# A change to a kernel

A Trainium2 kernel in Tile for eight cores. Each change is traced through the code before it is run; then its result is given, and at the end why.

## The inputs

From the reference program:

~~~python
kernel_name = 'mk_flamingo_gated_d2_seqx_r4_bf2016'
~~~

The reference program's inputs, by name, type and shape, before any split over the cores:

~~~text
x: bfloat16 [16, 256, 256]
ctx_1024: bfloat16 [16, 77, 256]
mask_BxSxS2_ff0: bfloat16 [16, 256, 77]
g_xattn: bfloat16 [2]
g_ffn: bfloat16 [2]
L0_xattn_w_q: bfloat16 [256, 256]
L0_xattn_b_q: bfloat16 [256]
L0_xattn_w_kv: bfloat16 [256, 512]
L0_xattn_b_kv: bfloat16 [512]
L0_xattn_w_out: bfloat16 [256, 256]
L0_xattn_b_out: bfloat16 [256]
L0_ffn_w1: bfloat16 [8, 256, 1024]
L0_ffn_b1: bfloat16 [8, 1024]
L0_ffn_w2: bfloat16 [8, 1024, 256]
L0_ffn_b2: bfloat16 [8, 256]
L0_ffn_wr: bfloat16 [256, 8]
L0_ffn_br: bfloat16 [8]
L1_xattn_wq_kernel: bfloat16 [256, 256]
L1_xattn_wq_bias: bfloat16 [256]
L1_xattn_wk_kernel: bfloat16 [256, 256]
L1_xattn_wk_bias: bfloat16 [256]
L1_xattn_wv_kernel: bfloat16 [256, 256]
L1_xattn_wv_bias: bfloat16 [256]
L1_ffn_Wg: bfloat16 [256, 8]
L1_ffn_bg: bfloat16 [8]
L1_ffn_W1: bfloat16 [8, 256, 256]
L1_ffn_b1: bfloat16 [8, 256]
L1_ffn_W2: bfloat16 [8, 256, 256]
L1_ffn_b2: bfloat16 [8, 256]
~~~

## The kernel

This version passes the check below.

~~~python
import numpy as np
import concourse.bass as bass
import concourse.tile as tile
from concourse import mybir
from concourse.libnrt import PhysicalAddress, get_dma_mask_from_physical, logical_to_physical_core_id
F32 = mybir.dt.float32
BF = mybir.dt.bfloat16
F16 = mybir.dt.float16
I32 = mybir.dt.int32
U32 = mybir.dt.uint32
AF = mybir.ActivationFunctionType
OP = mybir.AluOpType
AX = mybir.AxisListType
ET = mybir.EngineType
ALL = ("core_a", "core_b", "hbm")
Z = 77
E = 8
def input_shard_spec():
    return {
        "x": (ALL, None, None),
        "ctx_1024": (ALL, None, None),
        "mask_BxSxS2_ff0": (ALL, None, None),
    }
def _bf(a):
    import ml_dtypes
    return np.ascontiguousarray(a).astype(ml_dtypes.bfloat16)
def _consts():
    p = np.arange(128)
    ident = np.eye(128)
    ones = np.ones((128, 128))
    tri = (p[:, None] < p[None, :]).astype(np.float64)
    onerow = np.zeros((128, 128))
    onerow[0] = 1
    hm0 = np.zeros((128, 6))
    hm1 = np.zeros((128, 3))
    for c in range(96):
        hm0[c, c // 16] = 1
        hm1[c, c // 32] = 1
    big = -1e12
    m_sz = np.where(np.arange(Z)[None, :] >= p[:, None], big, 0.0)
    m_zs = np.zeros((128, 128))
    m_zs[:Z] = np.where(np.arange(Z)[:, None] >= p[None, :], big, 0.0)
    parts = (("ident", ident), ("onerow", onerow), ("orow", np.tile(onerow, (1, 2))), ("hm0", hm0), ("hm1", hm1), ("_", np.zeros((128, 1))), ("m_sz", m_sz), ("_2", np.zeros((128, 1))), ("m_zs", m_zs), ("ones", ones), ("tri", tri))
    cb = np.concatenate([v for _, v in parts], axis=1)
    off = {}
    o = 0
    for nme, v in parts:
        off[nme] = (o, v.shape[1])
        o += v.shape[1]
    kr = np.zeros((2, 16, 3, 6, 2, Z))
    for h in range(16):
        kr[0, h, h // 6, h % 6] = 1
    for h in range(8):
        kr[1, h, h // 3, h % 3] = 1
    cf = np.zeros((128, 16), np.float32)
    cf[:, 0:8] = np.arange(8)[None, :]
    for c in range(4):
        cf[:, 8 + c] = p + 128 * c
    hmx = np.repeat(hm0[:96], 2 * Z, axis=1)
    return _bf(cb), off, _bf(kr), cf, np.tile(np.arange(512, dtype=np.float16)[None, :], (128, 1)), _bf(hmx)
def kernel(tc, ins, outs, dbg=None):
    nc = tc.nc
    cb_np, cof, kr_np, cf_np, io_np, hmx_np = _consts()
    d_cb = nc.inline_tensor(cb_np, name="c_cb")
    d_kr = nc.inline_tensor(kr_np, name="c_kr")
    d_cf = nc.inline_tensor(cf_np, name="c_cf")
    d_io = nc.inline_tensor(io_np, name="c_io")
    d_hmx = nc.inline_tensor(hmx_np, name="c_hmx")
    out = outs[0]
    with tc.sbuf_pool(name="cst", bufs=1) as cst, tc.sbuf_pool(name="wk", bufs=1) as wk, tc.psum_pool(name="ps", bufs=1) as ps:
        def big(shape=(128, 1024)):
            return ps.tile(list(shape), F32, name="big", tag="big", bufs=2)
        def sm(shape=(128, 512), dt=F32):
            return ps.tile(list(shape), dt, name="sm", tag="sm", bufs=2)
        def acc(shape=(128, 512), dt=F32):
            return ps.tile(list(shape), dt, name="acc", tag="acc", bufs=2)
        RB1, RB2 = 0, 64
        rr = "(k p) f -> p k f"
        x = cst.tile([128, 4, 256], BF, name="x")
        nhalf = cst.tile([128, 2], F32, name="nhalf")
        rw = cst.tile([128, 4 * 288 + 3 * 256 + 16], BF, name="rw")
        wz = cst.tile([128, 128], BF, name="wz")
        nc.vector.memset(wz[:], 1.0)
        nc.vector.memset(rw[:, 0:576], 0.0)
        nc.vector.memset(nhalf[:], -0.5)
        xv = ins["x"][:, :, :].rearrange("b (t p) f -> p (b t) f", p=128)
        nc.sync.dma_start(out=x[:], in_=xv)
        cb = cst.tile([128, cb_np.shape[1]], BF, name="cb")
        nc.scalar.dma_start(out=cb[:], in_=d_cb[:, :])
        wqp = [cst.tile([128, 2, 288], BF, name=f"wqp{i}") for i in range(2)]
        wkp = [cst.tile([128, 2, 288], BF, name=f"wkp{i}") for i in range(2)]
        wv = [cst.tile([128, 2, 256], BF, name=f"wv{i}") for i in range(2)]
        rows = cst.tile([128, 128], BF, name="rows")
        bqk = [rw[:, j * 288:(j + 1) * 288] for j in range(4)]
        bvb = [rw[:, 1152 + j * 256:1408 + j * 256] for j in range(2)]
        bo = rw[:, 1664:1920]
        brt = [rw[:, 1920 + j * 8:1928 + j * 8] for j in range(2)]
        for i in range(2):
            nc.vector.memset(wqp[i][:, :, 256:288], 0.0)
            nc.vector.memset(wkp[i][:, :, 256:288], 0.0)
        nc.vector.memset(rw[:, 576:1936], 0.0)
        nc.vector.memset(rows[:], 0.0)
        ctx = cst.tile([Z, 2, 256], BF, name="ctx")
        nc.sync.dma_start(out=ctx[:], in_=ins["ctx_1024"][:, :, :].rearrange("b z f -> z b f"))
        nc.gpsimd.dma_start(out=wkp[0][:, :, 0:256], in_=ins["L0_xattn_w_kv"][:, 0:256].rearrange(rr, p=128))
        nc.gpsimd.dma_start(out=wqp[0][:, :, 0:256], in_=ins["L0_xattn_w_q"][:, :].rearrange(rr, p=128))
        def brow(eng, ap, dst):
            eng.dma_start(out=dst[0:1, 0:256], in_=ap.unsqueeze(0))
        brow(nc.sync, ins["L0_xattn_b_kv"][0:256], bqk[1])
        hmx = cst.tile([96, 6, 2 * Z], BF, name="hmx")
        nc.scalar.dma_start(out=hmx[:], in_=d_hmx[:, :].rearrange("p (j z) -> p j z", j=6))
        brow(nc.sync, ins["L0_xattn_b_q"][:], bqk[0])
        nc.scalar.dma_start(out=wv[0][:], in_=ins["L0_xattn_w_kv"][:, 256:512].rearrange(rr, p=128))
        kbd = [cst.tile([112, 3, 6 if i == 0 else 3, 2, Z], BF, name=f"kbd{i}") for i in range(2)]
        nc.sync.dma_start(out=kbd[0][96:112], in_=d_kr[0])
        brow(nc.scalar, ins["L0_xattn_b_kv"][256:512], bvb[0])
        nc.scalar.dma_start(out=wkp[1][:, :, 0:256], in_=ins["L1_xattn_wk_kernel"][:, :].rearrange(rr, p=128))
        nc.scalar.dma_start(out=wv[1][:], in_=ins["L1_xattn_wv_kernel"][:, :].rearrange(rr, p=128))
        brow(nc.sync, ins["L1_xattn_wk_bias"][:], bqk[3])
        brow(nc.sync, ins["L1_xattn_wv_bias"][:], bvb[1])
        msk = cst.tile([128, 4, Z], BF, name="msk")
        nc.sync.dma_start(out=msk[:], in_=ins["mask_BxSxS2_ff0"][:, :, :].rearrange("b (t p) z -> p (b t) z", p=128))
        wout = cst.tile([128, 2, 256], BF, name="wout")
        nc.sync.dma_start(out=wout[:], in_=ins["L0_xattn_w_out"][:, :].rearrange(rr, p=128))
        brow(nc.sync, ins["L0_xattn_b_out"][:], bo)
        gg = cst.tile([128, 4], BF, name="gg")
        nc.sync.dma_start(out=gg[:, 0:2], in_=ins["g_xattn"][:].partition_broadcast(128))
        nc.sync.dma_start(out=gg[:, 2:4], in_=ins["g_ffn"][:].partition_broadcast(128))
        cf = cst.tile([128, 16], F32, name="cf")
        nc.sync.dma_start(out=cf[:], in_=d_cf[:, :])
        def c(name):
            o, w = cof[name]
            return cb[:, o:o + w]
        ident = c("ident")
        w1 = [cst.tile([128, 2, 1024], BF, name=f"w1_{e}", tag=f"wa{e}") for e in range(E)]
        w2 = [cst.tile([128, 8, 256], BF, name=f"w2_{e}") for e in range(E)]
        wrt = [cst.tile([128, 2, 8], BF, name=f"wrt{i}") for i in range(2)]
        io = cst.tile([128, 512], F16, name="io")
        v1 = cst.tile([128, E, 2, 256], BF, name="v1")
        v2 = cst.tile([128, E, 2, 256], BF, name="v2")
        b2w = cst.tile([128, 256], BF, name="b2w")
        selT = cst.tile([128, 4, 128], BF, name="selT")
        yE_all = cst.tile([128, 4, 2, 512], BF, name="yE")
        yE4 = [yE_all[:, e] for e in range(4)]
        yE = yE4 + yE4
        xE4 = [cst.tile([128, 2, 512], BF, name=f"xE{e}") for e in range(4)]
        xE = xE4 + xE4
        xs = cst.tile([128, 2, 1024], BF, name="xs")
        ys = cst.tile([128, 2, 1024], BF, name="ys")
        def late_loads():
            nc.sync.dma_start(out=rows[RB1:RB1 + 64, :], in_=ins["L0_ffn_b1"][:, :].rearrange("e (i c) -> (e i) c", c=128))
            nc.sync.dma_start(out=rows[80:96, :], in_=ins["L1_ffn_b1"][:, :].rearrange("e (i c) -> (e i) c", c=128))
            nc.sync.dma_start(out=rows[RB2:RB2 + 16, :], in_=ins["L0_ffn_b2"][:, :].rearrange("e (i c) -> (e i) c", c=128))
            brow(nc.sync, ins["L1_xattn_wq_bias"][:], bqk[2])
            nc.sync.dma_start(out=wrt[0][:], in_=ins["L0_ffn_wr"][:, :].rearrange(rr, p=128))
            nc.sync.dma_start(out=brt[0][0:1, :], in_=ins["L0_ffn_br"][:].unsqueeze(0))
            nc.sync.dma_start(out=io[:], in_=d_io[:, :])
            nc.sync.dma_start(out=wqp[1][:, :, 0:256], in_=ins["L1_xattn_wq_kernel"][:, :].rearrange(rr, p=128))
            nc.sync.dma_start(out=kbd[1][96:112], in_=d_kr[1, :, :, 0:3])
            for e in range(E):
                nc.sync.dma_start(out=w1[e][:], in_=ins["L0_ffn_w1"][e].rearrange(rr, p=128))
                nc.sync.dma_start(out=w2[e][:], in_=ins["L0_ffn_w2"][e].rearrange(rr, p=128))
            nc.sync.dma_start(out=wrt[1][:], in_=ins["L1_ffn_Wg"][:, :].rearrange(rr, p=128))
            nc.sync.dma_start(out=brt[1][0:1, :], in_=ins["L1_ffn_bg"][:].unsqueeze(0))
            nc.sync.dma_start(out=v1[:], in_=ins["L1_ffn_W1"][:, :, :].rearrange("e (k p) f -> p e k f", p=128))
            nc.sync.dma_start(out=v2[:], in_=ins["L1_ffn_W2"][:, :, :].rearrange("e (k p) f -> p e k f", p=128))
        def late_fills(after):
            for buf, w in ((yE_all[:].rearrange("p e k n -> p (e k n)"), 4096), (xs[:, 0, 512:1024], 512), (xs[:, 1, 512:1024], 512), (selT[:].rearrange("p t s -> p (t s)"), 512), (b2w[:], 256)):
                n = w // 256
                v = buf.rearrange("p (n w) -> p n w", n=n)
                nc.gpsimd.tensor_copy(v[:, :, 0:1], after.unsqueeze(1).broadcast_to([128, n, 1]))
                for j in range(n):
                    nc.gpsimd.memset(v[:, j, :], 0.0)
            nc.sync.dma_start(out=b2w[0:8, :], in_=ins["L1_ffn_b2"][:, :])
        wt = cst.tile([128, 2], F32, name="wt")
        nc.scalar.activation(wt[:, 0:1], nhalf[:, 0:1], AF.Exp)
        tg = cst.tile([128, 4], F32, name="tg")
        nc.gpsimd.memset(kbd[1][0:96].rearrange("p g j b z -> p (g j b z)"), 0.0)
        bTb = cst.tile([128, 64], F32, name="bTb")
        def bias_cols2():
            pT = sm([128, 128])
            nc.tensor.matmul(pT[:, 0:96], lhsT=rows[:], rhs=ident[:, 0:96], start=True, stop=True)
            nc.vector.tensor_copy(bTb[:, 0:16], pT[:, 64:80])
            nc.vector.tensor_copy(bTb[:, 48:64], pT[:, 80:96])
            nc.vector.tensor_copy(bTb[:, 16:48].rearrange("p (a c) -> p a c", c=2), pT[:, 0:64].rearrange("p (a c) -> p a c", c=4)[:, :, 2:4])
        def warm(n, rhs, lhs=None):
            pw = acc()
            for _ in range(n):
                nc.tensor.matmul(pw[:, 0:rhs.shape[1]], lhsT=ident if lhs is None else lhs, rhs=rhs, start=True, stop=True, skip_group_check=True)
        def warm_table(fn, src):
            nc.scalar.activation(wt[0:src.shape[0], 0:1], src, fn)
        inv = float(1.0 / np.sqrt(32.0))
        ctxT = cst.tile([128, 2, 2, Z], BF, name="ctxT")
        warm(36, wz[:], wz[:])
        for b in range(2):
            p = sm([128, 2, 128], BF)
            for k in range(2):
                nc.tensor.transpose(p[:, k, 0:Z], ctx[:, b, k * 128:(k + 1) * 128], ident[0:Z, 0:Z])
            nc.scalar.activation(ctxT[:, :, b, :], p[:, :, 0:Z], AF.Identity)
        va = [cst.tile([Z, 2, 16 if i == 0 else 8, 17 if i == 0 else 33], BF, name=f"va{i}") for i in range(2)]
        def prep_k(i, pool):
            kts = []
            d = 16 if i == 0 else 32
            hg = 96 // d
            for g in range(3):
                p = pool()
                for k in range(2):
                    nc.tensor.matmul(p[0:96, 0:2 * Z], lhsT=wkp[i][:, k, g * 96:(g + 1) * 96], rhs=ctxT[:, k, :, :].rearrange("p b z -> p (b z)"), start=k == 0, stop=False)
                nc.tensor.matmul(p[0:96, 0:2 * Z], lhsT=bqk[2 * i + 1][:, g * 96:(g + 1) * 96], rhs=c("orow")[:, 0:2 * Z], start=False, stop=True)
                nh = min(hg, 256 // d - g * hg)
                if i == 0:
                    kt = wk.tile([96, 2 * Z], BF, name="kt", bufs=3)
                    nc.scalar.activation(kt[:], p[0:96, 0:2 * Z], AF.Identity)
                    kts.append((kt, nh))
                else:
                    for j in range(nh):
                        nc.scalar.activation(kbd[i][32 * j:32 * j + 32, g, j].rearrange("p b z -> p (b z)"), p[32 * j:32 * j + 32, 0:2 * Z], AF.Identity)
            return kts
        def split_k(eng, kts, g):
            kt, nh = kts[g]
            eng.tensor_tensor(
                out=kbd[0][0:96, g, 0:nh].rearrange("p j b z -> p j (b z)"),
                in0=kt[:].unsqueeze(1).broadcast_to([96, nh, 2 * Z]), in1=hmx[:, 0:nh, :], op=OP.mult)
        def prep_v(i, pool):
            d = 16 if i == 0 else 32
            nc.gpsimd.memset(va[i][:, :, :, d:d + 1], 1.0)
            for b in range(2):
                p = pool()
                for k in range(2):
                    nc.tensor.matmul(p[0:Z, 0:256], lhsT=ctxT[:, k, b, :], rhs=wv[i][:, k, :], start=k == 0, stop=False)
                nc.tensor.matmul(p[0:Z, 0:256], lhsT=c("onerow")[:, 0:Z], rhs=bvb[i], start=False, stop=True)
                nc.scalar.activation(va[i][:, b, :, 0:d], p[0:Z, 0:256].rearrange("z (h d) -> z h d", d=d), AF.Identity, scale=1.0 if i == 0 else tg[0:Z, 1:2])
        def ln_stats(xin, b):
            mv = wk.tile([128, 2, 2], F32, name="mv", bufs=3)
            for t in range(2):
                st = wk.tile([128, 6], F32, name="st", bufs=4)
                nc.vector.bn_stats(st[:], xin[:, 2 * b + t, :])
                nc.vector.bn_aggr(mv[:, t, :], st[:])
            rs = wk.tile([128, 2], F32, name="rs", bufs=3)
            ve = wk.tile([128, 2], F32, name="ve", bufs=3)
            nc.vector.tensor_scalar(ve[:].unsqueeze(2), mv[:, :, 1:2], 1e-5, None, OP.add)
            nc.gpsimd.tensor_tensor(rs[:], ve[:], nhalf[:], OP.pow)
            return mv, rs
        def ln_norm(xin, b, xn, o, mv, rs):
            p = sm([128, 2, 256], BF)
            for t in range(2):
                nc.vector.tensor_scalar(xn[:, o + t, :], xin[:, 2 * b + t, :], mv[:, t, 0:1], rs[:, t:t + 1], OP.subtract, OP.mult)
                for k in range(2):
                    nc.tensor.transpose(p[:, k, t * 128:(t + 1) * 128], xn[:, o + t, k * 128:(k + 1) * 128], ident)
            return p
        def ln_out(p, xnT, o, dve):
            if dve:
                nc.vector.tensor_copy(xnT[:, :, o * 128:o * 128 + 256], p[:])
            else:
                nc.scalar.activation(xnT[:, :, o * 128:o * 128 + 256], p[:], AF.Identity)
        def ln_T(xin, b, xn, xnT, o, dve=False):
            mv, rs = ln_stats(xin, b)
            ln_out(ln_norm(xin, b, xn, o, mv, rs), xnT, o, dve)
            return rs
        lastp = {}
        def attention(i, xin, xout, b):
            H = 16 if i == 0 else 8
            d = 256 // H
            hg = 96 // d
            xn = wk.tile([128, 2, 256], BF, name="xa", bufs=2)
            xnT = wk.tile([128, 2, 256], BF, name="xaT", bufs=2)
            mv, rs = ln_stats(xin, b)
            yield "S"
            pT = ln_norm(xin, b, xn, 0, mv, rs)
            yield "N"
            ln_out(pT, xnT, 0, b == 1)
            yield "T"
            qa = wk.tile([112, 3, 256], BF, name="qa", bufs=2)
            for g in range(3):
                p = sm()
                for k in range(2):
                    nc.tensor.matmul(p[0:96, 0:256], lhsT=wqp[i][:, k, g * 96:(g + 1) * 96], rhs=xnT[:, k, :], start=k == 0, stop=False)
                nc.tensor.matmul(p[0:96, 0:256], lhsT=bqk[2 * i][:, g * 96:(g + 1) * 96], rhs=c("orow"), start=False, stop=True)
                nc.scalar.activation(qa[0:96, g, :], p[0:96, 0:256], AF.Identity, scale=1.0 if i == 0 else inv)
            yield "Q"
            nm = wk.tile([128, 2, 112], BF, name="nm", bufs=2)
            nc.gpsimd.memset(nm[:], 0.0)
            def scores(o, g, nh, tt):
                masked = i == 1 or tt == 0
                nc.tensor.matmul(o, lhsT=qa[0:96, g, tt * 128:(tt + 1) * 128], rhs=kbd[i][0:96, g, 0:nh, b, :], start=True, stop=not masked)
                if masked:
                    m = c("m_sz") if i == 0 else msk1[:, 2 * b + tt, :]
                    nc.tensor.matmul(o, lhsT=ident, rhs=m.unsqueeze(1).broadcast_to([128, nh, Z]), start=False, stop=True)
            n2 = H - 2 * hg
            if b == 0:
                for tt in range(2):
                    p = big((128, 2, 512))
                    for g in range(2):
                        scores(p[:, g, 0:hg * Z].rearrange("p (j z) -> p j z", z=Z), g, hg, tt)
                    nc.vector.tensor_reduce(nm[:, tt, 96:96 + 2 * hg].rearrange("p (g j) -> p g j", g=2), p[:, :, 0:hg * Z].rearrange("p g (j z) -> p g j z", z=Z), AX.X, OP.max, negate=True)
                yield "C"
                p = big((128, 2, 512))
                for tt in range(2):
                    scores(p[:, tt, 0:n2 * Z].rearrange("p (j z) -> p j z", z=Z), 2, n2, tt)
                nc.vector.tensor_reduce(nm[:, :, 96 + 2 * hg:96 + H], p[:, :, 0:n2 * Z].rearrange("p t (j z) -> p t j z", z=Z), AX.X, OP.max, negate=True)
            else:
                for tt in range(2):
                    for g in range(3):
                        nh = min(hg, H - g * hg)
                        p = acc()
                        o = p[:, 0:nh * Z].rearrange("p (j z) -> p j z", z=Z)
                        scores(o, g, nh, tt)
                        nc.vector.tensor_reduce(nm[:, tt, 96 + g * hg:96 + g * hg + nh], o, AX.X, OP.max, negate=True)
            yield "D"
            p = sm([128, 256], BF)
            for tt in range(2):
                nc.tensor.transpose(p[0:112, tt * 128:(tt + 1) * 128], nm[:, tt, :], ident)
            nmx = p[96:112, :].unsqueeze(1).broadcast_to([16, 3, 256])
            if b == 0:
                nc.scalar.activation(qa[96:112, :, :], nmx, AF.Identity)
            else:
                nc.vector.tensor_copy(qa[96:112, :, :], nmx)
            yield "M"
            pt = wk.tile([Z, H, 256], BF, name="pt", tag="pt", bufs=2)
            for h0 in range(0, H, 4):
                p = big()
                for j in range(4):
                    g, jj = divmod(h0 + j, hg)
                    o = p[0:Z, j * 256:(j + 1) * 256]
                    nc.tensor.matmul(o, lhsT=kbd[i][0:112, g, jj, b, :], rhs=qa[0:112, g, :], start=True, stop=False, skip_group_check=True)
                    if i == 0:
                        nc.tensor.matmul(o[:, 0:Z], lhsT=ident[0:Z, 0:Z], rhs=c("m_zs")[0:Z, 0:Z], start=False, stop=True, skip_group_check=True)
                    else:
                        nc.tensor.matmul(o, lhsT=ident[0:Z, 0:Z], rhs=mskT[:, b, :], start=False, stop=True, skip_group_check=True)
                nc.scalar.activation(pt[:, h0:h0 + 4, :].rearrange("z h s -> z (h s)"), p[0:Z, :], AF.Exp)
            lastp[i] = pt
            yield "E"
            ao = wk.tile([128, 2, 256], BF, name="ao", bufs=2)
            for tt in range(2):
                t = 2 * b + tt
                p = acc()
                pv = p[:, 0:H * (d + 1)].rearrange("p (h e) -> p h e", e=d + 1)
                for h in range(H):
                    nc.tensor.matmul(pv[:, h, :], lhsT=pt[:, h, tt * 128:(tt + 1) * 128], rhs=va[i][:, b, h, :], start=True, stop=True, skip_group_check=True)
                rc = wk.tile([128, 16], F32, name="rc", bufs=2)
                nc.vector.reciprocal(rc[:, 0:H].unsqueeze(2), pv[:, :, d:d + 1])
                if i == 0:
                    nc.vector.tensor_tensor(ao[:, tt, :].rearrange("p (h d) -> p h d", d=d), pv[:, :, 0:d], rc[:, 0:H].unsqueeze(2).broadcast_to([128, H, d]), OP.mult)
                else:
                    af = wk.tile([128, 256], F32, name="af", bufs=2)
                    nc.vector.tensor_tensor(af[:].rearrange("p (h d) -> p h d", d=d), pv[:, :, 0:d], rc[:, 0:H].unsqueeze(2).broadcast_to([128, H, d]), OP.mult)
                    nc.vector.tensor_tensor(xout[:, t, :], af[:], xin[:, t, :], OP.add)
            if i == 0:
                pp = sm([128, 2, 2, 128], BF)
                for tt in range(2):
                    for k in range(2):
                        nc.tensor.transpose(pp[:, tt, k, :], ao[:, tt, k * 128:(k + 1) * 128], ident)
                aoT = wk.tile([128, 2, 2, 128], BF, name="aoT", bufs=2)
                nc.vector.tensor_copy(aoT[:], pp[:])
                po = sm([128, 2, 256])
                for tt in range(2):
                    nc.tensor.matmul(po[:, tt, :], lhsT=c("onerow"), rhs=bo, start=True, stop=False, skip_group_check=True)
                    for k in range(2):
                        nc.tensor.matmul(po[:, tt, :], lhsT=aoT[:, tt, k, :], rhs=wout[:, k, :], start=False, stop=k == 1, skip_group_check=True)
                sl = slice(2 * b, 2 * b + 2)
                nc.vector.scalar_tensor_tensor(out=xout[:, sl, :], in0=po[:], scalar=tg[:, 0:1], in1=xin[:, sl, :], op0=OP.mult, op1=OP.add)
            yield "F"
        def route(i, b, xnT, m8, ix, o):
            pl = sm([128, 2, 8])
            for t in range(2):
                u = o + t
                for k in range(2):
                    nc.tensor.matmul(pl[:, t, :], lhsT=xnT[:, k, u * 128:(u + 1) * 128], rhs=wrt[i][:, k, :], start=k == 0, stop=False)
                nc.tensor.matmul(pl[:, t, :], lhsT=c("onerow"), rhs=brt[i], start=False, stop=True)
            for t in range(2):
                nc.vector.max(m8[:, 2 * b + t, :], pl[:, t, :])
                nc.vector.max_index(ix[:, 2 * b + t, :], m8[:, 2 * b + t, :], pl[:, t, :])
        def moe1(xin, xout, b):
            xn = wk.tile([128, 2, 256], BF, name="xa", bufs=2)
            xnT = wk.tile([128, 2, 256], BF, name="xaT", bufs=2)
            ln_T(xin, b, xn, xnT, 0)
            m8 = wk.tile([128, 4, 8], F32, name="m8", bufs=2)
            ix = wk.tile([128, 4, 8], U32, name="ix", bufs=2)
            route(1, b, xnT, m8, ix, 0)
            sl = slice(2 * b, 2 * b + 2)
            sel = wk.tile([128, 2, 8], BF, name="sel1", bufs=2)
            nc.vector.tensor_tensor(sel[:], cf[:, 0:8].unsqueeze(1).broadcast_to([128, 2, 8]), ix[:, sl, 0:1].broadcast_to([128, 2, 8]), OP.is_equal)
            yield
            p = sm([128, 2, 128], BF)
            for t in range(2):
                nc.tensor.transpose(p[0:8, t, :], sel[:, t, :], ident)
            nc.vector.tensor_copy(selT[0:8, sl, :], p[0:8, :, :])
            mk = wk.tile([128, E, 256], BF, name="mk", bufs=2)
            for e2 in range(E // 2):
                p = sm([128, 2, 256])
                for j in range(2):
                    for t in range(2):
                        e = 2 * e2 + j
                        nc.tensor.matmul(p[:, j, t * 128:(t + 1) * 128], lhsT=sel[:, t, e:e + 1].broadcast_to([128, 128]), rhs=ident, start=True, stop=True, skip_group_check=True)
                if e2 % 2:
                    nc.scalar.activation(mk[:, 2 * e2:2 * e2 + 2, :], p[:], AF.Identity)
                else:
                    nc.vector.tensor_copy(mk[:, 2 * e2:2 * e2 + 2, :], p[:])
            yield
            hE = wk.tile([128, E, 2, 256], BF, name="hE", tag="pt", bufs=2)
            for e2 in range(E // 2):
                ph = big((128, 2, 2, 256))
                for j in range(2):
                    e = 2 * e2 + j
                    for it in range(2):
                        for k in range(2):
                            nc.tensor.matmul(ph[:, j, it, :], lhsT=v1[:, e, k, it * 128:(it + 1) * 128], rhs=xnT[:, k, :], start=k == 0, stop=k == 1, skip_group_check=True)
                        nc.scalar.activation(hE[:, e, it, :], ph[:, j, it, :], AF.Gelu, bias=bTb[:, 48 + 2 * e + it:49 + 2 * e + it])
            yield
            y = acc([128, 2, 256])
            for t in range(2):
                nc.tensor.matmul(y[:, t, :], lhsT=selT[:, 2 * b + t, :], rhs=b2w[:], start=t == 0, stop=False, skip_group_check=True)
            for e in range(E):
                nc.vector.tensor_tensor(hE[:, e], hE[:, e], mk[:, e, :].unsqueeze(1).broadcast_to([128, 2, 256]), OP.mult)
                for t in range(2):
                    for it in range(2):
                        nc.tensor.matmul(y[:, t, :], lhsT=hE[:, e, it, t * 128:(t + 1) * 128], rhs=v2[:, e, it, :], start=False, stop=e == E - 1 and it == 1, skip_group_check=True)
            for t in range(2):
                nc.vector.scalar_tensor_tensor(out=xout[2 * b + t][:], in0=y[:, t, :], scalar=tg[:, 3:4], in1=xin[:, 2 * b + t, :], op0=OP.mult, op1=OP.add)
        def moe0_in(xin, b, st):
            if b == 0:
                st["xn"] = wk.tile([128, 4, 256], BF, name="xn", bufs=1)
                st["xnT"] = wk.tile([128, 2, 512], BF, name="xnT", bufs=2)
                st["m8"] = wk.tile([128, 4, 8], F32, name="m8", bufs=2)
                st["ix"] = wk.tile([128, 4, 8], U32, name="ix", bufs=2)
            st["rs"] = ln_T(xin, b, st["xn"], st["xnT"], 2 * b)[:, 0:1]
            route(0, b, st["xnT"], st["m8"], st["ix"], 2 * b)
        def moe0(xin, xout, stt):
            nit = 8
            xn, m8, ix = stt["xn"], stt["m8"], stt["ix"]
            sel = wk.tile([128, 4, 16], BF, name="sel", bufs=2)
            iob = cf[:, 0:8].unsqueeze(1).broadcast_to([128, 4, 8])
            ixb = ix[:, :, 0:1].broadcast_to([128, 4, 8])
            nc.vector.tensor_tensor(sel[:, :, 0:8], iob, ixb, OP.is_gt)
            nc.vector.tensor_tensor(sel[:, :, 8:16], iob, ixb, OP.is_equal)
            gs = wk.tile([128, 4], F32, name="gs", bufs=2)
            warm(14, sel[:].rearrange("p t e -> p (t e)"))
            pc = sm([128, 512])
            for t in range(4):
                nc.tensor.matmul(pc[:, 0:16], lhsT=c("ones"), rhs=sel[:, t, :], start=t == 0, stop=t == 3)
            cnt = wk.tile([128, 16], I32, name="cnt", bufs=2)
            nc.vector.tensor_copy(cnt[:, 0:8], pc[:, 0:8])
            nc.vector.tensor_scalar(cnt[:, 8:16], pc[:, 8:16], 1.0, None, OP.max)
            pr = sm([128, 4, 8])
            for t in range(4):
                nc.tensor.matmul(pr[:], lhsT=c("ones"), rhs=sel[:, t, 0:8].unsqueeze(1).broadcast_to([128, 4, 8]), start=t == 0, stop=False, skip_group_check=True)
            for t in range(3):
                nc.tensor.matmul(pr[:, t + 1:4, :], lhsT=c("ones"), rhs=sel[:, t, 8:16].unsqueeze(1).broadcast_to([128, 3 - t, 8]), start=False, stop=False, skip_group_check=True)
            nc.tensor.matmul(pr[:], lhsT=c("tri"), rhs=sel[:, :, 8:16], start=False, stop=True, skip_group_check=True)
            pos = wk.tile([128, 4, 8], F32, name="pos", bufs=2)
            nc.vector.tensor_tensor(pos[:], pr[:], sel[:, :, 8:16], OP.mult)
            slot = wk.tile([128, 4], F32, name="slot", bufs=2)
            nc.vector.tensor_reduce(slot[:], pos[:], AX.X, OP.add)
            sl16 = wk.tile([128, 4], F16, name="sl16", bufs=2)
            nc.vector.tensor_copy(sl16[:], slot[:])
            perm = wk.tile([128, 4, 512], BF, name="perm", tag="perm", bufs=1)
            for t in range(4):
                nc.vector.tensor_scalar(perm[:, t, :], io[:], slot[:, t:t + 1], None, OP.is_equal)
            gd = wk.tile([128, 4], F32, name="gd")
            nc.vector.tensor_tensor(gd[:].unsqueeze(2), m8[:, :, 1:2], m8[:, :, 0:1], OP.subtract)
            nc.scalar.activation(gd[:], gd[:], AF.Exp)
            warm_table(AF.Gelu, gd[:, 0:1])
            gi = wk.tile([128, 4], F32, name="gi")
            nc.vector.tensor_scalar(gi[:], gd[:], 1.0, None, OP.add)
            nc.vector.reciprocal(gi[:], gi[:])
            nc.vector.tensor_scalar(gs[:], gi[:], tg[:, 2:3], None, OP.mult)
            warm(8, perm[:, 0, 0:128])
            px = [sm(), sm()]
            for t in range(4):
                for k in range(2):
                    nc.tensor.matmul(px[k][:], lhsT=xn[:, t, k * 128:(k + 1) * 128], rhs=perm[:, t, :], start=t == 0, stop=t == 3)
            nc.vector.tensor_copy(xs[:, 0, 0:512], px[0][:])
            nc.scalar.activation(xs[:, 1, 0:512], px[1][:], AF.Identity)
            _, ov = nc.values_load_multi_w_load_instructions(cnt[0:1, 0:8], engines=(ET.DVE, ET.Pool), min_val=0, max_val=512, skip_runtime_bounds_check_because="prefix counts over 512 tokens")
            _, cv = nc.values_load_multi_w_load_instructions(cnt[0:1, 8:16], engines=(ET.PE, ET.Activation, ET.DVE), min_val=1, max_val=512, skip_runtime_bounds_check_because="counts over 512 tokens, clamped to 1 or more")
            def window(e):
                eng = nc.vector if e < 4 else nc.gpsimd
                eng.tensor_copy(xE[e][:], xs[:, :, bass.ds(ov[e], 512)])
            for e in range(1, 4):
                window(e)
            one = (1, 1)
            for e in range(0, E, 2):
                nc.tensor.move_shape([nc.tensor.shape_register(2 * e + j) for j in range(4)], [[(1 - j % 2, cv[e + j // 2]), one, one, one] for j in range(4)])
                nc.scalar.move_shape([nc.scalar.shape_register(2 * e + j) for j in range(4)], [[(1, cv[e + j // 2]), (512, 2) if j % 2 else one, one, one] for j in range(4)])
            for e in range(0, E, 4):
                nc.vector.move_shape([nc.vector.shape_register(e + j) for j in range(4)], [[(1, cv[e + j]), one, one, one] for j in range(4)])
            def up(e, hT):
                sp, sz = nc.tensor.shape_register(2 * e), nc.tensor.shape_register(2 * e + 1)
                sa, sa2 = nc.scalar.shape_register(2 * e), nc.scalar.shape_register(2 * e + 1)
                def mm(o, it, start):
                    for k in range(2):
                        nc.tensor.matmul(o.shape_from_register(sp), lhsT=w1[e][:, k, it * 128:(it + 1) * 128], rhs=(xE[e][:, k, :] if e else xs[:, k, 0:512]).shape_from_register(sp), start=start and k == 0, stop=k == 1)
                for i4 in range(0, nit, 4):
                    pb = big((128, 2, 512))
                    for j in range(2):
                        r = RB1 + e * nit + i4 + j
                        nc.tensor.matmul(pb[:, j, :].shape_from_register(sp), lhsT=rows[:], rhs=ident[:, r:r + 1].broadcast_to([128, 512]).shape_from_register(sz), start=True, stop=False)
                        mm(pb[:, j, :], i4 + j, False)
                    nc.scalar.activation(hT[:, i4:i4 + 2, :].shape_from_register(sa2), pb[:].shape_from_register(sa2), AF.Gelu)
                    yield
                    for j in (2, 3):
                        p1 = sm()
                        mm(p1[:], i4 + j, True)
                        nc.scalar.activation(hT[:, i4 + j, :].shape_from_register(sa), p1[:].shape_from_register(sa), AF.Gelu, bias=bTb[:, 14 + e * 4 + i4 // 2 + j:15 + e * 4 + i4 // 2 + j])
                        yield
            def down(e, hT):
                sp, sv = nc.tensor.shape_register(2 * e), nc.vector.shape_register(e)
                for f in range(2):
                    py = acc()
                    for it in range(nit):
                        nc.tensor.matmul(py[:].shape_from_register(sp), lhsT=w2[e][:, it, f * 128:(f + 1) * 128], rhs=hT[:, it, :].shape_from_register(sp), start=it == 0, stop=it == nit - 1)
                        if it == nit // 2 - 1:
                            yield
                    nc.vector.tensor_scalar((yE[e][:, f, :] if e else ys[:, f, 0:512]).shape_from_register(sv), py[:].shape_from_register(sv), bTb[:, e * 2 + f:e * 2 + f + 1], None, OP.add)
                    yield
                if e:
                    nc.vector.tensor_copy(ys[:, :, bass.ds(ov[e], 512)], yE[e])
                yield
            hTs = [wk.tile([128, nit, 512], BF, name="hT", tag="pt", bufs=2)]
            for _ in up(0, hTs[0]):
                pass
            p = acc()
            for t in range(4):
                nc.tensor.matmul(p[:, t * 128:(t + 1) * 128], lhsT=sl16[:, t:t + 1].broadcast_to([128, 128]), rhs=ident, start=True, stop=True, skip_group_check=True)
            slb = wk.tile([128, 512], F16, name="slb", bufs=1)
            nc.vector.tensor_copy(slb[:], p[:])
            permT = wk.tile([128, 4, 512], BF, name="permT", bufs=1)
            for q in range(4):
                nc.vector.tensor_scalar(permT[:, q, :], slb[:], cf[:, 8 + q:9 + q], None, OP.is_equal)
            for e in range(E):
                dn = down(e, hTs[e])
                if e + 1 < E:
                    if e + 4 < E:
                        window(e + 4)
                    hTs.append(wk.tile([128, nit, 512], BF, name="hT", tag="pt", bufs=2))
                    for j, _ in enumerate(up(e + 1, hTs[-1])):
                        if j:
                            next(dn, None)
                for _ in dn:
                    pass
            warm_table(AF.Exp, hTs[-1][:, nit - 1, 0:1])
            ysT = wk.tile([128, 4, 256], BF, name="ysT", tag="perm", bufs=1)
            for q2 in range(2):
                p = sm([128, 2, 2, 128], BF)
                for q in range(2):
                    for f in range(2):
                        cc = (2 * q2 + q) * 128
                        nc.tensor.transpose(p[:, q, f, :], ys[:, f, cc:cc + 128], ident)
                nc.scalar.activation(ysT[:, 2 * q2:2 * q2 + 2, :], p[:].rearrange("p q f c -> p q (f c)"), AF.Identity)
            for t in range(4):
                p = acc([128, 256])
                for q in range(4):
                    nc.tensor.matmul(p[:], lhsT=permT[:, q, t * 128:(t + 1) * 128], rhs=ysT[:, q, :], start=q == 0, stop=q == 3)
                nc.vector.scalar_tensor_tensor(out=xout[:, t, :], in0=p[:], scalar=gs[:, t:t + 1], in1=xin[:, t, :], op0=OP.mult, op1=OP.add)
            warm(50, ysT[:, 0, 0:128])
        def steps(*gens):
            for g in gens:
                next(g, None)
        def run(gens, text):
            for w in text.split():
                got = next(gens[int(w[0])])
                assert got == w[1:], (w, got)
        x1 = cst.tile([128, 4, 256], F32, name="x1", tag="xr", bufs=2)
        msk1 = cst.tile([128, 4, Z], BF, name="msk1")
        mskT = cst.tile([Z, 2, 256], BF, name="mskT")
        def prep_m():
            nc.gpsimd.tensor_scalar(msk1[:], msk[:], -1e9, None, OP.mult)
            for b in range(2):
                p = acc([128, 256], BF)
                for t in range(2):
                    nc.tensor.transpose(p[0:Z, t * 128:(t + 1) * 128], msk1[:, 2 * b + t, :], ident)
                nc.scalar.activation(mskT[:, b, :], p[0:Z, :], AF.Identity)
        ag = (attention(0, x, x1, 0), attention(0, x, x1, 1))
        with tc.manual_schedule(engines={ET.DVE, ET.Activation, ET.PE}):
            run(ag, "0S 1S")
            kts = prep_k(0, acc)
            run(ag, "0N 0T")
            split_k(nc.vector, kts, 0)
            split_k(nc.gpsimd, kts, 2)
            run(ag, "1N")
            split_k(nc.vector, kts, 1)
            run(ag, "1T 0Q 1Q 0C")
            nc.scalar.activation(tg[:], gg[:], AF.Tanh)
            prep_v(0, acc)
            run(ag, "0D")
            prep_k(1, acc)
            run(ag, "1D 0M 0E")
            prep_v(1, acc)
            prep_m()
            run(ag, "1M 1E")
        late_loads()
        run(ag, "0F 1F")
        st0 = {}
        moe0_in(x1, 0, st0)
        warm(14, st0["xnT"][:, 0, 0:128])
        moe0_in(x1, 1, st0)
        warm(8, st0["xn"][:, 2, 0:128])
        warm(10, st0["xnT"][:, 0, 256:384])
        late_fills(st0["rs"])
        if dbg is not None:
            nc.gpsimd.dma_start(out=dbg["x1"][:, :, :].rearrange("t p f -> p t f"), in_=x1[:])
        bias_cols2()
        x2 = cst.tile([128, 4, 256], F32, name="x2", tag="xr", bufs=2)
        moe0(x1, x2, st0)
        if dbg is not None:
            nc.gpsimd.dma_start(out=dbg["x2"][:, :, :].rearrange("t p f -> p t f"), in_=x2[:])
        x3 = cst.tile([128, 4, 256], F32, name="x3", tag="xr", bufs=2)
        mine = [cst.tile([128, 256], BF, name=f"mine{t}") for t in range(4)]
        every = [cst.tile([128, 7, 256], BF, name=f"every{t}", tag=f"wa{t}") for t in range(4)]
        with tc.collective(replica_groups=[list(range(8))], shared_outs=[v[:] for v in every], sems=4) as cc:
            ag = (attention(1, x2, x3, 0), attention(1, x2, x3, 1))
            m0, m1 = moe1(x3, mine, 0), moe1(x3, mine, 1)
            run(ag, "0S 0N 0T 1S 1N 1T 0Q 0C 0D 1Q 0M 0E 1D 1M 0F 1E")
            warm_table(AF.Gelu, lastp[1][0:Z, 7, 255:256])
            steps(m0, m0, m0)
            run(ag, "1F")
            steps(m1, m1, m1, m0, m1)
            if dbg is not None:
                nc.gpsimd.dma_start(out=dbg["x3"][:, :, :].rearrange("t p f -> p t f"), in_=x3[:])
            for arm in tc.SwitchCoreId([ET.Pool, ET.SP]):
                par = arm.node_id_4
                first = arm.logical - arm.logical % 8
                phys = [logical_to_physical_core_id(first % 128 + r, par, trn_type="TRN2") for r in range(8)]
                rank = arm.logical % 8
                if rank:
                    pa = PhysicalAddress.from_phys(phys[0], node_id=par)
                    for t in range(4):
                        cc.remote_dma(every[t][:, rank - 1, :], mine[t][:], remote_sem=cc.sems[t], pid=pa.pnc, routing_id=pa.rid, dma_engine_mask=get_dma_mask_from_physical(phys[rank], phys[0]))
                else:
                    cc.wait_entry_barrier(synchronizes=[v[:] for v in every])
                    inc = sum(bin(get_dma_mask_from_physical(phys[r], phys[0])).count("1") for r in range(1, 8))
                    ov = out[:, :, :].rearrange("(r b) (t p) f -> p r b t f", r=8, p=128)
                    for t in range(4):
                        nc.sync.dma_start(out=ov[:, 0, t // 2, t % 2, :], in_=mine[t][:])
                    for t in range(4):
                        cc.wait_inc(cc.sems[t], inc, acquire=[every[t][:]])
                        nc.sync.dma_start(out=ov[:, 1:8, t // 2, t % 2, :], in_=every[t][:])
~~~

## The check

Each version is built for the chip and then run in the instruction-level simulator with its race detector on. The run must end, and the outputs must be finite and agree with the reference within bounds. A version can fail by a data race, a semaphore race, a deadlock, NaN or inf, wrong values, a read of memory that it has not written, or a refusal by the build. The simulator fills memory that was never written with NaN and refuses most reads of bytes that still belong to an earlier tile. Tile gives a tile its slot at its first write; tiles of one tag take their slots in the order in which the code first writes them, while other ready work may be reordered; a deadlock over slots is found when the kernel is built. The race detector takes semaphore waits and drains, with what follows from them, as order. Queue order serves between TensorE's matmuls and transposes, except in the row-tile case below; on another engine it does not order a compute instruction's write after an earlier compute instruction's read, whatever the distance. It also counts as data races, when nothing orders them, two engines on one PSUM bank and 32-partition quadrant, reads included; two matmuls from different row tiles of one tiling mode into one bank and quadrant; and two Pool instructions in which different Q7 cores both read or both write the same 16 partitions, the cores being counted from each operand's start partition. A wait on an engine's compute instruction covers its earlier compute instructions. Most reads of SBUF or PSUM bytes last written under another tensor's name are refused, padding included.

## Change 1, to the kernel above

~~~diff
--- before.py
+++ after.py
@@ -68,8 +68,8 @@
     d_hmx = nc.inline_tensor(hmx_np, name="c_hmx")
     out = outs[0]
     with tc.sbuf_pool(name="cst", bufs=1) as cst, tc.sbuf_pool(name="wk", bufs=1) as wk, tc.psum_pool(name="ps", bufs=1) as ps:
-        def big(shape=(128, 1024)):
-            return ps.tile(list(shape), F32, name="big", tag="big", bufs=2)
+        def big(shape=(128, 1024), dt=F32):
+            return ps.tile(list(shape), dt, name="big", tag="big", bufs=2)
         def sm(shape=(128, 512), dt=F32):
             return ps.tile(list(shape), dt, name="sm", tag="sm", bufs=2)
         def acc(shape=(128, 512), dt=F32):
@@ -241,8 +241,8 @@
             nc.vector.tensor_scalar(ve[:].unsqueeze(2), mv[:, :, 1:2], 1e-5, None, OP.add)
             nc.gpsimd.tensor_tensor(rs[:], ve[:], nhalf[:], OP.pow)
             return mv, rs
-        def ln_norm(xin, b, xn, o, mv, rs):
-            p = sm([128, 2, 256], BF)
+        def ln_norm(xin, b, xn, o, mv, rs, pool=None):
+            p = (pool or sm)([128, 2, 256], BF)
             for t in range(2):
                 nc.vector.tensor_scalar(xn[:, o + t, :], xin[:, 2 * b + t, :], mv[:, t, 0:1], rs[:, t:t + 1], OP.subtract, OP.mult)
                 for k in range(2):
@@ -266,7 +266,7 @@
             xnT = wk.tile([128, 2, 256], BF, name="xaT", bufs=2)
             mv, rs = ln_stats(xin, b)
             yield "S"
-            pT = ln_norm(xin, b, xn, 0, mv, rs)
+            pT = ln_norm(xin, b, xn, 0, mv, rs, big)
             yield "N"
             ln_out(pT, xnT, 0, b == 1)
             yield "T"
@@ -318,6 +318,8 @@
             yield "M"
             pt = wk.tile([Z, H, 256], BF, name="pt", tag="pt", bufs=2)
             for h0 in range(0, H, 4):
+                if h0 == H // 2:
+                    yield "E1"
                 p = big()
                 for j in range(4):
                     g, jj = divmod(h0 + j, hg)
@@ -329,7 +331,7 @@
                         nc.tensor.matmul(o, lhsT=ident[0:Z, 0:Z], rhs=mskT[:, b, :], start=False, stop=True, skip_group_check=True)
                 nc.scalar.activation(pt[:, h0:h0 + 4, :].rearrange("z h s -> z (h s)"), p[0:Z, :], AF.Exp)
             lastp[i] = pt
-            yield "E"
+            yield "E2"
             ao = wk.tile([128, 2, 256], BF, name="ao", bufs=2)
             for tt in range(2):
                 t = 2 * b + tt
@@ -345,6 +347,7 @@
                     af = wk.tile([128, 256], F32, name="af", bufs=2)
                     nc.vector.tensor_tensor(af[:].rearrange("p (h d) -> p h d", d=d), pv[:, :, 0:d], rc[:, 0:H].unsqueeze(2).broadcast_to([128, H, d]), OP.mult)
                     nc.vector.tensor_tensor(xout[:, t, :], af[:], xin[:, t, :], OP.add)
+            yield "V"
             if i == 0:
                 pp = sm([128, 2, 2, 128], BF)
                 for tt in range(2):
@@ -352,6 +355,7 @@
                         nc.tensor.transpose(pp[:, tt, k, :], ao[:, tt, k * 128:(k + 1) * 128], ident)
                 aoT = wk.tile([128, 2, 2, 128], BF, name="aoT", bufs=2)
                 nc.vector.tensor_copy(aoT[:], pp[:])
+                yield "P"
                 po = sm([128, 2, 256])
                 for tt in range(2):
                     nc.tensor.matmul(po[:, tt, :], lhsT=c("onerow"), rhs=bo, start=True, stop=False, skip_group_check=True)
@@ -423,8 +427,15 @@
                 st["xnT"] = wk.tile([128, 2, 512], BF, name="xnT", bufs=2)
                 st["m8"] = wk.tile([128, 4, 8], F32, name="m8", bufs=2)
                 st["ix"] = wk.tile([128, 4, 8], U32, name="ix", bufs=2)
-            st["rs"] = ln_T(xin, b, st["xn"], st["xnT"], 2 * b)[:, 0:1]
+            mv, rs = ln_stats(xin, b)
+            st["rs"] = rs[:, 0:1]
+            yield "S"
+            p = ln_norm(xin, b, st["xn"], 2 * b, mv, rs)
+            yield "N"
+            ln_out(p, st["xnT"], 2 * b, b == 1)
+            yield "T"
             route(0, b, st["xnT"], st["m8"], st["ix"], 2 * b)
+            yield "R"
         def moe0(xin, xout, stt):
             nit = 8
             xn, m8, ix = stt["xn"], stt["m8"], stt["ix"]
@@ -579,23 +590,17 @@
             split_k(nc.gpsimd, kts, 2)
             run(ag, "1N")
             split_k(nc.vector, kts, 1)
-            run(ag, "1T 0Q 1Q 0C")
+            run(ag, "1T 0Q 0C 1Q 0D")
             nc.scalar.activation(tg[:], gg[:], AF.Tanh)
             prep_v(0, acc)
-            run(ag, "0D")
             prep_k(1, acc)
-            run(ag, "1D 0M 0E")
-            prep_v(1, acc)
-            prep_m()
-            run(ag, "1M 1E")
+            run(ag, "1D 0M 0E1 0E2 1M 1E1 0V 0P 1E2 0F")
+            st0 = {}
+            ag += (moe0_in(x1, 0, st0), moe0_in(x1, 1, st0))
+            run(ag, "2S 1V 2N 1P 2T 1F 3S 2R 3N 3T 3R")
         late_loads()
-        run(ag, "0F 1F")
-        st0 = {}
-        moe0_in(x1, 0, st0)
-        warm(14, st0["xnT"][:, 0, 0:128])
-        moe0_in(x1, 1, st0)
-        warm(8, st0["xn"][:, 2, 0:128])
-        warm(10, st0["xnT"][:, 0, 256:384])
+        prep_v(1, acc)
+        prep_m()
         late_fills(st0["rs"])
         if dbg is not None:
             nc.gpsimd.dma_start(out=dbg["x1"][:, :, :].rearrange("t p f -> p t f"), in_=x1[:])
@@ -610,10 +615,10 @@
         with tc.collective(replica_groups=[list(range(8))], shared_outs=[v[:] for v in every], sems=4) as cc:
             ag = (attention(1, x2, x3, 0), attention(1, x2, x3, 1))
             m0, m1 = moe1(x3, mine, 0), moe1(x3, mine, 1)
-            run(ag, "0S 0N 0T 1S 1N 1T 0Q 0C 0D 1Q 0M 0E 1D 1M 0F 1E")
+            run(ag, "0S 0N 0T 1S 1N 1T 0Q 0C 0D 1Q 0M 0E1 0E2 1D 1M 0V 0F 1E1 1E2")
             warm_table(AF.Gelu, lastp[1][0:Z, 7, 255:256])
             steps(m0, m0, m0)
-            run(ag, "1F")
+            run(ag, "1V 1F")
             steps(m1, m1, m1, m0, m1)
             if dbg is not None:
                 nc.gpsimd.dma_start(out=dbg["x3"][:, :, :].rearrange("t p f -> p t f"), in_=x3[:])
~~~

### Trace

1. The diff, hunk by hunk.
 - `big` gains a `dt` argument; tag `big`, 2 slots of 4 KiB per partition, two banks each.
 - `ln_norm` gains `pool`; its PSUM tile is `[128, 2, 256]` BF, 1 KiB.
 - `attention` passes `big` to `ln_norm`, touching tags `big` and `sm`.
 - The exp loop gains `yield "E1"` at `h0 == H // 2`, and the old `"E"` becomes `"E2"`.
 - `yield "V"` follows the value product, and `yield "P"` follows the `aoT` copy, for `i == 0` only.
 - `moe0_in` becomes a generator yielding S, N, T, R; the second half evacuates on VectorE.
 - The first schedule is rewritten. `moe0_in` moves inside the `manual_schedule` block, `prep_v(1)` and `prep_m` move out of it, and three `warm` calls go.
 - The layer 1 run strings take the new labels.

2. `big` with `dt`. Is a BF tile legal there, and does it fit? `p[:, k, t*128:...]` covers 512 BF elements, 1024 bytes, inside the first bank of a slot. The four writers are PE transposes of 2-byte elements with unit step, even length 128, starting at multiples of 256 bytes. The Trainium skill's PSUM page states that such pairs each fill an aligned word, so every element lands at its own address. The largest tile of the tag is still 4 KiB, so PSUM stays at 4 + 2 + 2 = 8 banks. Closed.

3. Do the labels agree with the yields? For `i = 0`, `H = 16`, `h0` runs 0, 4, 8, 12, and `"E1"` comes before `h0 = 8`, once. For `i = 1`, `H = 8`, `h0` is 0, 4, and `"E1"` comes before 4.
 Generator 0 of layer 0 must yield S N T Q C D M E1 E2 V P F; the strings give 0S, 0N 0T, 0Q 0C, 0D, 0M 0E1 0E2, 0V 0P, 0F. Generator 1 lacks C: 1S, 1N, 1T, 1Q, 1D, 1M 1E1, 1E2, 1V, 1P, 1F. Generators 2 and 3 give S N T R each.
 In layer 1, generator 0 is S N T Q C D M E1 E2 V F and generator 1 ends E1 E2, then `"1V 1F"`. The parse `w[1:]` of `0E1` is `E1`. `ag += (...)` makes a tuple of four, so index 3 exists. No assertion fires.

4. Can a slot be held across a step while two further tiles of its tag are first written?
 - `big`: 0N holds one, released at 0T before 1N takes the next. 0C, 0D and each exp trip write and evacuate within one step. Between 0E2, 1E1 and 1E2 no `big` tile is held.
 - `sm`: 2N holds `p`, 1P takes the second slot and `nc.vector.tensor_copy(aoT[:], pp[:])` frees it in the same step, 2T frees `p`, and then 1F takes `po`. At most two are live. 2R then takes `pl`, read by `max` and `max_index` in the step; 3N and 3T follow.
 - `acc`: `prep_k`, `prep_v`, 1D and V each evacuate per tile.
 No cycle over PSUM slots.

5. SBUF tags. `mv` and `rs` have 3 slots and four stats calls: the fourth, 3S, needs the tiles of 0S, whose last readers are in 0N, long before. `pt` has 2 slots for the two layer 0 attentions, and the `ao` and `aoT` tiles have one slot per half. `xn` (bufs 1) is created once, under `b == 0`, at 2S. `qa` and `nm` have two slots for two halves. Closed.

6. Are the data of the moved phases written first? 2S reads `x1[:, 0:2]`, written by the `scalar_tensor_tensor` in 0F, which comes earlier. 3S reads `x1[:, 2:4]` after 1F. `prep_v(1, acc)` reads `tg[0:Z, 1:2]`, written by the Tanh inside the block, and `ctxT` and `wv[1]`, both earlier. `prep_m` reads `msk`, loaded early; outside `prep_m`, `msk1`, `mskT` and `va[1]` are first read in layer 1. `late_fills(st0["rs"])` gets the slice set at 3S, the same half as before. All of these have a prior writer.

7. The remaining operands of the moved `moe0_in` are those of `route`, executed at 2R and 3R:
 `nc.tensor.matmul(pl[:, t, :], lhsT=xnT[:, k, u * 128:(u + 1) * 128], rhs=wrt[i][:, k, :], ...)` and `... rhs=brt[i]`, with `i = 0`.
 Who writes `wrt[0]`? It is allocated by `wrt = [cst.tile([128, 2, 8], BF, name=f"wrt{i}") ...]`, with no memset. The only writer in the file is `nc.sync.dma_start(out=wrt[0][:], in_=ins["L0_ffn_wr"]...)`, inside `late_loads`. Defining that function issues nothing; its one call is `late_loads()`.

8. Where does that call stand? In the changed text it follows the line `run(ag, "2S 1V 2N 1P 2T 1F 3S 2R 3N 3T 3R")`, at the outer indentation, after the `manual_schedule` block. Before the change `late_loads()` preceded both `moe0_in` calls. Now 2R's first matmul, `t = 0, k = 0`, reads `wrt[0][:, 0, :]`, 8 columns on 128 partitions, before any write of that tile has been traced.

9. Could the scheduler reverse this by letting the DMA go first? Dependencies follow the access history in code order, so the DMA comes after the matmul as a write after a read; it cannot become the matmul's producer. The tile also gets its slot only at its first write, which is that DMA, so at the matmul no write stands behind the read. All eight `wrt[0]` matmuls of the two halves (2 × 2 per half) are in this position.

10. `brt[0]` is a lesser case: `nc.vector.memset(rw[:, 576:1936], 0.0)` covers columns 1920 to 1928, so those bytes are written, but as zeros in place of `L0_ffn_br`. That alone would leave the router bias out, a finite value fault met only after step 8.

11. Other late loads. `rows`, `io` and `w1` are read by `bias_cols2` or `moe0`, after the call. `wqp[1]`, `bqk[2]` and `kbd[1][96:112]` are read in layer 1. `prep_k(1)` uses `wkp[1]` and `bqk[3]`, both early. Only the router's weights and bias were overtaken. The removed `warm` calls wrote `acc` tiles that nothing read.

12. Weighing. The labels, slots and moved producers hold. The certain fault, on every schedule, is the read of `wrt[0]` with no earlier writer; the zero bias in `brt[0]` ranks after it. The forecast is a read of never-written memory, reported at the build or in the simulator.

Verdict before the run: it reads memory that it has not written, or goes out of bounds (chance of passing: 3 in 100).

### Result

The version read memory that it had not written, or went out of bounds.

~~~text
concourse.bass_interp.WorkerFailure: Worker process crashed during simulation: 1 (exit code 1), 2 (exit code 1), 3 (exit code 1), 4 (exit code 1), 5 (exit code 1), 6 (exit code 1), 7 (exit code 1), 8 (exit code 1)
Worker 1 raised RuntimeError: Attempt to read data for sbuf tensor wrt0_169 (id: 42) accessed memory that's uninitialized
(The other workers' errors are in this exception's `raised`, and on stderr.)
~~~

## Trying a fix

Steps 7 to 9 found it. Tensor `wrt0_169` in worker 1's message is `wrt[0]`, named by `name=f"wrt{i}"`; all eight workers stopped. The call `late_loads()` has to precede 2R and 3R, which also restores the writer of `brt[0]` from step 10.

~~~diff
--- before.py
+++ after.py
@@ -596,8 +596,8 @@
             prep_k(1, acc)
             run(ag, "1D 0M 0E1 0E2 1M 1E1 0V 0P 1E2 0F")
+            late_loads()
             st0 = {}
             ag += (moe0_in(x1, 0, st0), moe0_in(x1, 1, st0))
             run(ag, "2S 1V 2N 1P 2T 1F 3S 2R 3N 3T 3R")
-        late_loads()
         prep_v(1, acc)
         prep_m()
~~~

Both router operands now have their DMA as writer in code order, so the matmuls of `route` wait for it. The DMAs stand on the sync queue, outside the engines of `manual_schedule`, and wait for nothing that comes later. No tile or byte is added. The remaining risk is a fault further on that the first read hid, in the held `sm` tiles or the moved `prep_v(1, acc)`; the recount of the slots shows none. Chance of passing: 86 in 100.

The patched version passed the check.

The run confirms that the eight cores' check passes once `late_loads()` is traced before `2R` and `3R`; the patched version was not run on a chip. The patch cures the fault and keeps the interleaved schedule and the `big` tiles of change 1. Calling `late_loads()` before the `manual_schedule` block would also put the writer first.

## Why change 1 failed

The deciding rule is that in straight-line code a read depends for its data only on writes traced before it: a load traced later becomes a write after that read, never its producer. The rule comes from how dependencies follow code order, and the run that failed and the run that passed both bear it out. In the first kernel `late_loads()` preceded both `moe0_in` calls.

The fault would be there on a chip too: no wait makes the matmuls follow the load, so the logits would come from whatever those SBUF bytes held. That was not run.

The trace in hindsight. Steps 7 and 8 decided it, and they hold. Step 12's "at the build or in the simulator" is settled as the simulator. Step 10's second fault, zeros for `L0_ffn_br`, is absent from the patched version, where that load is also traced first; no run met it alone. The recounts of labels and slots in steps 3 to 5 fit the pass of the patched version, which keeps the same run strings.

To carry over. When a phase is moved earlier past a call that issues loads or other writes, list each operand of that phase and check that every write it needs is still traced before its first read.
